# A change to a kernel

A Trainium2 kernel in raw Bass. Each change is traced through the code before it is run; then its result is given, and at the end why.

## The inputs

From the reference program:

~~~python
kernel_name = 'mk_adj_ffn_d1_adj_r2_80bec1'
~~~

The reference program's inputs, by name, type and shape:

~~~text
x: float32 [2048, 512]
adj: float32 [2048, 2048]
L0_gnn_adj_scaling_factor: float32 []
L0_gnn_weight: float32 [512, 512]
L0_gnn_wgt_alpha: float32 []
L0_gnn_act_alpha: float32 []
L0_gnn_act_alpha2: float32 []
L0_ffn_Wr: float32 [512, 16]
L0_ffn_br: float32 [16]
L0_ffn_W1: float32 [16, 512, 512]
L0_ffn_b1: float32 [16, 512]
L0_ffn_g1: float32 [16, 512]
L0_ffn_be1: float32 [16, 512]
L0_ffn_W2: float32 [16, 512, 512]
L0_ffn_b2: float32 [16, 512]
~~~

## The kernel

This version passes the check below. Parts that the changes do not touch are left out, as marked.

~~~python
from contextlib import ExitStack
import numpy as np
import concourse.bass as bass
from concourse import mybir
ALU = mybir.AluOpType
ACT = mybir.ActivationFunctionType
F32 = mybir.dt.float32
F32R = mybir.dt.float32r
I32 = mybir.dt.int32
AX_X = mybir.AxisListType.X
P = 128
N = 2048
D = 512
E = 16
T = N // P
C = D // P
TOP = 2
SLOTS = (TOP * N - E) // P + E
SLOTS += SLOTS % 2
TAB = SLOTS + 6
QUARTERS = 4
TQ = T // QUARTERS
STEPS = T // 2
LN_EPS = 1e-5
MAGIC = 1.5 * 2.0 ** 23
# ... lines 26 to 32 stand in the diff
    COLS[_name] = (_at, _at + _w)
    _at += _w
CONSTS = _at
def constants():
    k = np.zeros((P, CONSTS), np.float32)
    p = np.arange(P)
    def put(name, v):
        a, b = COLS[name]
        k[:, a:b] = v
    put("ident", np.eye(P))
    put("tri", p[:, None] < p[None, :])
    put("ones", 1.0)
    put("iota_row", p[None, :])
    put("iota_slot", np.arange(TAB)[None, :])
# ... lines 47 to 54 stand in the diff
    put("minus_one", -1.0)
    return k
class Chain:
    def __init__(self, eng, sem):
        self.eng, self.sem = eng, sem
        self.base, self.n, self.i, self.per = 0, 0, None, 0
    def link(self, ins):
        self.need(self.mark(ins))
    def mark(self, ins):
        self.n += 1
        ins.then_inc(self.sem, 1)
        return self.base + self.n
    def need(self, at):
        self.eng.wait_ge(self.sem, at if self.i is None else self.i * self.per + at)
    def enter(self, i, per):
        self.base, self.n, self.i, self.per = self.base + self.n, 0, i, per
# ... lines 71 to 77 stand in the diff
        where = [first]
        def place(name, shape, dt):
            size = int(np.prod(shape[1:])) * 4
            t = nc.alloc_sbuf_tensor_at(name, shape, dt, offset=where[0])
            where[0] += (size + 31) // 32 * 32
            assert where[0] <= usable, (name, where[0], usable)
            return t
        def sem(name):
            return ctx.enter_context(nc.semaphore(name))
        k_sb = place("k_sb", [P, CONSTS], F32)
        sc = place("sc", [P, 4], F32)
        g1_sb = place("g1_sb", [P, E * C], F32)
# ... lines 90 to 96 stand in the diff
        stats = place("stats", [P, 4, 6], F32)
        mv = place("mv", [P, T, 2], F32)
        rstd = place("rstd", [P, T, 2], F32)
# ... lines 100 to 107 stand in the diff
        sup = place("sup", [P, T, D], F32R)
        adj_raw = place("adj_raw", [P, 2, 2, D], F32)
        adj_hi = place("adj_hi", [P, 2, 2, D], F32R)
        adj_lo = place("adj_lo", [P, 2, 2, D], F32R)
# ... lines 112 to 114 left out
        end_adj = where[0]
        w_int = place("w_int", [P, C * D], F32R)
        x_sb = place("x_sb", [P, T, D], F32)
        xn = place("xn", [P, 2, D], F32)
        xn_t = place("xn_t", [P, 2, D], F32)
        gw_raw = place("gw_raw", [P, C * D], F32)
        relu_sb = place("relu_sb", [P, 2, D], F32)
# ... lines 122 to 129 stand in the diff
        end_w = where[0]
        where[0] = max(end_w, end_adj)
        ffn0 = where[0]
        xg = place("xg", [P, 2, D], F32)
        xt_hi = place("xt_hi", [P, 2, D], F32R)
        xt_lo = place("xt_lo", [P, 2, D], F32R)
        h_hat = place("h_hat", [P, 2, D], F32)
        g_sb = place("g_sb", [P, 2, D], F32)
# ... lines 138 to 145 stand in the diff
        h_mv = place("h_mv", [P, 2, 2], F32)
        h_rs = place("h_rs", [P, 2, 4], F32)
        hit_row_at = where[0]
        hit_row = place("hit_row", [P, TOP * T, P], F32R)
        assert where[0] <= end_gnn
        where[0] = ffn0
        hit_slot = place("hit_slot", [P, TOP * T * TAB], F32)
        hit_val = place("hit_val", [P, TOP, 3, T * TAB], F32R)
        assert where[0] <= hit_row_at
        ps = ctx.enter_context(nc.psum_tensor("ps", [P, 8, D], F32))
        def const(name):
            a, b = COLS[name]
            return k_sb[:, a:b]
# ... lines 159 to 167 left out
        pool_turn = sem("pool_turn")
# ... lines 169 to 193 left out
        xn_t_ok = sem("xn_t_ok")
        router_mm = sem("router_mm")
        logits_ok = sem("logits_ok")
# ... lines 197 to 202 stand in the diff
        ranks = sem("ranks")
        tok_ok = sem("tok_ok")
        pos_ok = sem("pos_ok")
# ... lines 206 to 211 left out
        raw_in = [sem(f"raw{n}_in") for n in (1, 2)]
        split_hi = [sem(f"split{n}_hi") for n in (1, 2)]
        split_lo = [sem(f"split{n}_lo") for n in (1, 2)]
        gathered = [sem(f"gathered{i}") for i in range(2)]
# ... lines 216 to 222 stand in the diff
        h_hat_ok = sem("h_hat_ok")
        h_tp = sem("h_tp")
        gelu_ok = sem("gelu_ok")
        g_hi_ok = sem("g_hi_ok")
        g_lo_ok = sem("g_lo_ok")
        mm2 = sem("mm2")
        y_ok = sem("y_ok")
        scattered = sem("scattered")
# ... lines 231 to 237 left out
        def h_ps(par):
            return ps[:, 2 + par, :]
        def ht_ps(par):
            return ps[:, 4 + par, :]
        def y_ps(par):
            return ps[:, 6 + par, :]
        def load_plan(eng, j):
            return eng.value_load(plan[0:1, bass.ds(j, 1)], min_val=0, max_val=2 ** 20 - 1)
        def expert_in(word, i):
            return (word >> (4 * i)) & (E - 1)
        def starts_in(word, i):
            return (word >> (16 + i)) & 1
        LOOP0, TRIPS0 = 2, (STEPS - 4) // 2
        @block.sync
        def _(sp):
            sp.dma_start(sc[:, :], scalars).then_inc(scalars_in, 16)
            sp.dma_start(gw_raw[:, :], gnn_w).then_inc(gw_in, 16)
            sp.dma_start(k_sb[:, :], consts).then_inc(consts_in, 16)
# ... lines 256 to 265 left out
            for q in range(QUARTERS):
                for par in range(2):
                    if q:
                        sp.wait_ge(adj_lo_ok, STEPS * q - 1 + par)
                    load_adj(q, par, par)
                with sp.Fori(1, STEPS // 2) as j:
                    for par in range(2):
                        sp.wait_ge(adj_lo_ok, j * 2 + (STEPS * q - 1 + par))
# ... lines 274 to 298 stand in the diff
        def _(pool):
            own = Chain(pool, pool_own)
            pool.dma_start(g1_sb[:, :], g1).then_inc(small_in, 16)
            pool.dma_start(be1_sb[:, :], be1).then_inc(small_in, 16)
            pool.dma_start(br_sb[:, :], br).then_inc(small_in, 16)
# ... lines 304 to 311 stand in the diff
                pool.dma_start(out[N + h * P // 2:N + (h + 1) * P // 2, :], k_sb[h * P // 2:(h + 1) * P // 2, 0:D]
                               ).then_inc(scattered, 16)
            pool.wait_ge(w_var, 1)
            pool.tensor_tensor(small[:, 13:14], small[:, 12:13], neg_half, ALU.pow).then_inc(w_rstd, 1)
            pool.wait_ge(x_var, 1)
            pool.tensor_tensor(rstd[:, :, 0], rstd[:, :, 1], neg_half.to_broadcast([P, T]), ALU.pow).then_inc(x_rstd, 1)
            for t in range(T):
                pool.wait_ge(mid_ok, t + 1)
                own.link(pool.tensor_scalar(rstd[:, t, 1:2], mv[:, t, 1:2], LN_EPS, None, ALU.add))
# ... lines 321 to 337 stand in the diff
            for k in range(TOP):
                pool.tensor_tensor(hit_val[:, k, 0, :].rearrange("p (a s) -> p a s", a=T),
                                   hit_slot[:, k * T * TAB:(k + 1) * T * TAB].rearrange("p (a s) -> p a s", a=T),
                                   const("token_1").unsqueeze(2).to_broadcast([P, T, TAB]), ALU.mult).then_inc(hit_toks, 1)
            pool.wait_ge(tok_ok, 1)
            for s in range(2):
                own.link(pool.tensor_copy(idx_g[:, s:s + 1], tok_i[:, s:s + 1]))
# ... lines 345 to 386 stand in the diff
        @block.scalar
        def _(act):
            def hi_step(par, arrived, before):
                act.wait_ge(adj_in[par], arrived)
                if before is not None:
                    act.wait_ge(adj_mm, before + 1)
                act.activation(adj_hi[:, par, :, :], adj_raw[:, par, :, :], ACT.Copy, scale=small[:, 0:1]).then_inc(adj_hi_ok, 1)
            def g_hi(t, par):
                act.wait_ge(xq_t, t + 1)
                act.activation(xq_hi[:, par, :], side_bank(0, par), ACT.Copy, bias=-MAGIC).then_inc(xq_hi_ok, 1)
            def g_relu(t, par):
# ... lines 398 to 400 left out
                act.activation(relu_sb[:, par, :], side_bank(0, 2 + par), ACT.Relu, scale=small[:, 5:6]).then_inc(relu_ok, 1)
            def finish_xn(t):
# ... lines 403 to 406 left out
                act.activation(xn[:, t % 2, :], x_sb[:, t, :], ACT.Identity, scale=rstd[:, t, 0:1],
                               bias=rstd[:, t, 1:2]).then_inc(xn_ok, 1)
                act.dma_start(out[t * P:(t + 1) * P, :], x_sb[:, t, :]).then_inc(mid_out[t % 2], 16)
                act.wait_ge(xn_ok, t + 1)
                act.dma_start(xn_rows[t * P:(t + 1) * P, :], xn[:, t % 2, :]).then_inc(mid_out[t % 2], 16)
            def finish_t(t):
                act.wait_ge(xn_tp, t + 1)
                act.activation(xn_t[:, t % 2, :], side_bank(t // TQ + 1, t % 2), ACT.Copy).then_inc(xn_t_ok, 1)
            def g_sup(t, par):
                act.wait_ge(sup_round, t + 1)
                act.activation(sup[:, :, :].rearrange("p t d -> p (t d)")[:, bass.ds(t * D, D)], relu_sb[:, par, :],
                               ACT.Copy, bias=-MAGIC).then_inc(sup_ok, 1)
# ... lines 419 to 440 left out
            for q in range(1, QUARTERS):
                t0 = TQ * (q - 1)
                in0 = 16 * (STEPS // 2) * q
                for m in range(STEPS):
                    hi_step(m % 2, in0 + 16 * (m // 2 + 1), STEPS * q + m - 1)
# ... lines 446 to 448 left out
                        finish_xn(t0 + m - 1)
            def split(n, par, arrived):
                act.wait_ge(raw_in[n], arrived)
# ... lines 452 to 466 stand in the diff
                act.wait_ge(x_tp, s + 1)
                act.activation(xt_hi[:, par, :], xt_ps(par), ACT.Copy).then_inc(x_hi_ok, 1)
            def slot_h_hat(s, par):
                act.wait_ge(h_rstd, s + 1)
                act.activation(h_hat[:, par, :], h_ps(par), ACT.Identity, scale=h_rs[:, par, 0:1],
                               bias=h_rs[:, par, 1:2]).then_inc(h_hat_ok, 1)
# ... lines 473 to 479 stand in the diff
                act.wait_ge(mid_out[i], 16 * T)
            act.wait_ge(pos_ok, 1)
            for t in range(T, 2 * T):
                ins = act.activation(hit_row[:, t, :], const("iota_row"), ACT.Square, scale=-1.0, bias=pos_row[:, t:t + 1])
            ins.then_inc(row_hits, 1)
            act.wait_ge(row_hits, 1)
            rows_2 = hit_row[:, T:, :].rearrange("p a b -> p (a b)")
            act.activation(rows_2, rows_2.bitcast(F32), ACT.Relu, scale=-1.0, bias=const("ones")[:, 0:1]).then_inc(row_hits, 1)
            act.preload_act_table(ACT.Gelu)
            act.wait_ge(table_ok, 1)
            word = load_plan(act, 0)
            live = act.value_load(pairs[0:1, 0:1], min_val=1, max_val=SLOTS // 2)
            slot_x_hi(0, 0)
            slot_x_hi(1, 1)
# ... lines 494 to 517 stand in the diff
            link = own.link
            dve.wait_ge(scalars_in, 16)
            link(dve.reciprocal(small[:, 0:4], sc[:, 0:4]))
            link(dve.tensor_scalar(small[:, 4:5], sc[:, 0:1], sc[:, 3:4], 1.0 / N_ACT, ALU.mult, ALU.mult))
            link(dve.tensor_scalar(small[:, 6:7], sc[:, 2:3], 1.0 / N_ACT, None, ALU.mult))
            link(dve.tensor_scalar(small[:, 7:8], sc[:, 1:2], 1.0 / N_WGT, None, ALU.mult))
            link(dve.tensor_tensor(small[:, 5:6], small[:, 6:7], small[:, 7:8], ALU.mult))
            dve.wait_ge(gw_in, 16)
            for c in range(C):
                ins = dve.bn_stats(stats[:, c, :], gw_raw[:, c * D:(c + 1) * D])
            link(ins)
            dve.bn_aggr(small[:, 8:10], stats[:, :, :].rearrange("p a b -> p (a b)")).then_inc(w_means, 1)
# ... lines 530 to 533 left out
            dve.tensor_tensor(small[:, 15:16], small[:, 14:15], small[:, 9:10], ALU.add).then_inc(w_means, 1)
            dve.wait_ge(w_sums, 2)
            dve.tensor_scalar(small[:, 12:13], side_bank(0, 1)[:, 0:1], D * D / (D * D - 1.0) / P, None,
                              ALU.mult).then_inc(w_var, 1)
            for t in range(T):
                if t % 4 == 0:
                    dve.wait_ge(x_in[t // 4], 16)
                ins = dve.bn_stats(stats[:, t % 4, :], x_sb[:, t, :])
                if t % 4 == 3:
                    link(ins)
                    for u in range(4):
                        ins = dve.bn_aggr(mv[:, t - 3 + u, :], stats[:, u, :])
                    link(ins)
            dve.tensor_scalar(rstd[:, :, 1], mv[:, :, 1], LN_EPS, None, ALU.add).then_inc(x_var, 1)
# ... lines 548 to 551 left out
            dve.tensor_scalar(w_int[:, :], gw_raw[:, :], MAGIC, MAGIC, ALU.add, ALU.subtract).then_inc(w_ready, 1)
# ... lines 553 to 565 left out
            def round_x(par):
                dve.tensor_scalar(xq[:, par, :], xq[:, par, :], N_ACT, MAGIC, ALU.mult, ALU.add).then_inc(xq_ready, 1)
            def x_lo(t, par):
                dve.wait_ge(xq_hi_ok, t + 1)
                dve.scalar_tensor_tensor(xq_lo[:, par, :], side_bank(0, par), MAGIC, xq_hi[:, par, :].bitcast(F32),
                                         ALU.subtract, ALU.subtract).then_inc(xq_lo_ok, 1)
# ... lines 572 to 577 left out
            def lo_step(par, n):
                dve.wait_ge(adj_hi_ok, n)
                dve.scalar_tensor_tensor(adj_lo[:, par, :, :].rearrange("p a b -> p (a b)"),
                                         adj_raw[:, par, :, :].rearrange("p a b -> p (a b)"), small[:, 0:1],
                                         adj_hi[:, par, :, :].rearrange("p a b -> p (a b)").bitcast(F32),
                                         ALU.mult, ALU.subtract).then_inc(adj_lo_ok, 1)
# ... lines 584 to 625 left out
            def split(n, par, ready):
                dve.wait_ge(split_hi[n], ready)
                dve.tensor_tensor(w_lo[:, n, par * C * D:(par + 1) * C * D], w_raw[:, n, par, :],
                                  w_hi[:, n, par * C * D:(par + 1) * C * D].bitcast(F32), ALU.subtract).then_inc(split_lo[n], 1)
            def add_gnn(t):
                dve.scalar_tensor_tensor(x_sb[:, t, :], acc_bank(t // TQ, t % TQ), small[:, 4:5], x_sb[:, t, :],
                                         ALU.mult, ALU.add).then_inc(acc_read, 1)
            def statistics(t):
                dve.wait_ge(acc_read, t + 1)
                link(dve.bn_stats(stats[:, t % 4, :], x_sb[:, t, :]))
                dve.bn_aggr(mv[:, t, :], stats[:, t % 4, :]).then_inc(mid_ok, 1)
            def add_br(t):
# ... lines 638 to 647 stand in the diff
                            add_gnn(t)
                    if m < TQ:
                        statistics(t0 + m)
                    if 3 <= m < 3 + TQ:
                        add_br(t0 + m - 3)
            dve.wait_ge(adj_mm, STEPS * QUARTERS + 1)
            for t in range(T - TQ, T):
                add_gnn(t)
# ... lines 656 to 668 stand in the diff
            add_br(T - 1)
            dve.wait_ge(small_in, 64)
            dve.wait_ge(logits_ok, T)
            def te(i):
                return rt[:, i, :].rearrange("p (t e) -> p t e", e=E)
# ... lines 674 to 683 left out
            dve.tensor_tensor(te(0), logits[:, :, :], over_e(v16(0)), ALU.subtract).then_inc(exp_in, 1)
# ... lines 685 to 697 left out
            dve.tensor_tensor(et(7).rearrange("p e t -> p t e"), te(4), te(6), ALU.add).then_inc(picked, 1)
# ... lines 699 to 711 left out
                                   const("full_tiles").unsqueeze(1).to_broadcast([P, E, E]), ALU.is_gt))
# ... lines 713 to 737 left out
            dve.tensor_tensor(hit_slot[:, :].rearrange("p (a s) -> p a s", a=A),
                              const("iota_slot").unsqueeze(1).to_broadcast([P, A, TAB]),
                              pos_slot.unsqueeze(2).to_broadcast([P, A, TAB]), ALU.is_equal).then_inc(slot_hits, 1)
            dve.wait_ge(slot_hits, 1)
            for k in range(TOP):
# ... lines 743 to 745 left out
                half = hit_slot[:, k * T * TAB:(k + 1) * T * TAB]
                for n, v in ((1, rt[:, 13, k * T:(k + 1) * T]), (2, rt[:, 13, 32 + k * T:32 + (k + 1) * T])):
                    ins = dve.tensor_tensor(hit_val[:, k, n, :].rearrange("p (a s) -> p a s", a=T),
                                            half.rearrange("p (a s) -> p a s", a=T),
                                            v.unsqueeze(2).to_broadcast([P, T, TAB]), ALU.mult)
                ins.then_inc(hits_ok, 1)
            slot_f = rt[:, 11, 0:TAB]
            started = rt[:, 0:4, :].rearrange("p a b -> p (a b)")[:, 0:TAB * E].rearrange("p (s e) -> p s e", e=E)
            link(dve.tensor_tensor(started, const("iota_slot").unsqueeze(2).to_broadcast([P, TAB, E]),
# ... lines 755 to 762 stand in the diff
            new = rt[:, 11, 64:64 + TAB]
            not_last = rt[:, 11, 128:128 + TAB]
            link(dve.tensor_scalar(not_last, slot_f, float(E - 1), None, ALU.is_lt))
            link(dve.memset(new, 0.0))
            link(dve.tensor_tensor(new[:, 0:TAB - 1], slot_f[:, 1:TAB], slot_f[:, 0:TAB - 1], ALU.not_equal))
            link(dve.tensor_tensor(new[:, 0:TAB - 1], new[:, 0:TAB - 1], not_last[:, 1:TAB], ALU.mult))
            starts = rt[:, 12, 0:TAB]
            PAIRS = SLOTS // 2
# ... lines 771 to 790 left out
            link(dve.tensor_scalar(rt[:, 10, 0:TAB], tab[:, 0, :], 0.0, const("dump_row_1"), ALU.is_equal, ALU.mult))
            link(dve.scalar_tensor_tensor(scat_i[:, :], tab[:, 0, :], -1.0, rt[:, 10, 0:TAB], ALU.add, ALU.add))
            link(dve.tensor_copy(rt[:, 10, 128:128 + TAB], tab[:, 1, :]))
            dve.tensor_tensor(gate[:, 1:TAB + 1], rt[:, 10, 128:128 + TAB], tab[:, 2, :], ALU.add).then_inc(table_ok, 1)
            def slot_x_lo(s, par):
                dve.wait_ge(x_hi_ok, s + 1)
                dve.tensor_tensor(xt_lo[:, par, :], xt_ps(par), xt_hi[:, par, :].bitcast(F32), ALU.subtract).then_inc(x_lo_ok, 1)
            def slot_stats(s, par):
# ... lines 799 to 805 stand in the diff
                    dve.wait_ge(split_hi[n], e + 2)
# ... lines 807 to 815 stand in the diff
            slot_x_lo(1, 1)
            slot_stats(0, 0)
            slot_x_lo(2, 0)
# ... lines 819 to 844 stand in the diff
            ones = const("ones")
            pe.wait_ge(consts_in, 16)
            for i, col in ((0, 8), (1, 15)):
                pe.wait_ge(w_means, i + 1)
                pe.matmul(side_bank(0, i)[:, 0:1], ones, small[:, col:col + 1], start=True, stop=True).then_inc(w_sums, 1)
            def transpose_x(t, par):
                pe.wait_ge(xq_ready, t + 1)
                for c in range(C):
                    ins = pe.transpose(side_bank(0, par)[:, c * P:(c + 1) * P], xq[:, par, c * P:(c + 1) * P], ident)
                ins.then_inc(xq_t, 1)
            def support(t, par):
# ... lines 856 to 858 left out
                for part in (xq_hi, xq_lo):
                    for c in range(C):
                        ins = pe.matmul(side_bank(0, 2 + par), part[:, par, c * P:(c + 1) * P],
                                        w_int[:, c * D:(c + 1) * D],
                                        start=part is xq_hi and c == 0, stop=part is xq_lo and c == C - 1)
                ins.then_inc(sup_mm, 1)
            sup_flat = sup[:, :, :].rearrange("p t d -> p (t d)")
            def step(q, m, par, n, first=False, last=False):
                pe.wait_ge(adj_lo_ok, n)
                for k in range(2):
                    for i in range(TQ):
                        for part in (adj_hi, adj_lo):
                            ins = pe.matmul(acc_bank(q, i), part[:, par, k, i * P:(i + 1) * P],
# ... lines 872 to 874 left out
                ins.then_inc(adj_mm, 1)
            pe.sem_inc(adj_mm, 1)
# ... lines 877 to 899 left out
            def finish_t(t):
# ... lines 901 to 903 left out
                for c in range(C):
                    ins = pe.transpose(side_bank(t // TQ + 1, t % 2)[:, c * P:(c + 1) * P],
                                       xn[:, t % 2, c * P:(c + 1) * P], ident)
                ins.then_inc(xn_tp, 1)
            def router(t):
# ... lines 909 to 911 left out
                for c in range(C):
                    ins = pe.matmul(side_bank(t // TQ + 1, 2 + t % 2)[:, 0:E], xn_t[:, t % 2, c * P:(c + 1) * P],
                                    wr_sb[:, c * E:(c + 1) * E], start=c == 0, stop=c == C - 1)
                ins.then_inc(router_mm, 1)
# ... lines 916 to 938 left out
            pe.matmul(ps[:, 1, 0:E * T], ones, chosen, start=True, stop=True).then_inc(ranks, 1)
            for k in range(TOP):
# ... lines 941 to 944 left out
                for t in range(T):
                    ins = pe.matmul(ps[:, 2, 0:3 * TAB].rearrange("p (n s) -> p n s", n=3), hit_row[:, k * T + t, :],
                                    hit_val[:, k, :, t * TAB:(t + 1) * TAB],
                                    start=k == 0 and t == 0, stop=k == TOP - 1 and t == T - 1)
            ins.then_inc(table_mm, 1)
            def rows_t(s, par, landed):
                pe.wait_ge(gathered[par], landed)
# ... lines 952 to 999 stand in the diff
    import concourse.bacc as bacc
    from concourse.bass_utils import run_bass_kernel_spmd
    def chunked(w):
        w = np.asarray(w)
        w = w.reshape(-1, C, P, w.shape[-1]).transpose(0, 2, 1, 3)
        return np.ascontiguousarray(w.reshape(-1, C * w.shape[-1]))
    def rows(v):
        return np.ascontiguousarray(np.broadcast_to(v, (P, v.size)))
# ... lines 1008 to 1010 left out
    ins = {
# ... lines 1012 to 1019 left out
        "g1": by_hidden[0],
        "be1": by_hidden[1],
        "w2": chunked(L0_ffn_W2),
        "b2": np.asarray(L0_ffn_b2),
        "consts": constants(),
    }
    nc = bacc.Bacc("TRN2", target_bir_lowering=False, num_devices=1)
# ... lines 1027 to 1033 stand in the diff
~~~

## The check

Each version is built for the chip and then run in the instruction-level simulator with its race detector on. The run must end, and the outputs must be finite and agree with the reference within bounds. A version can fail by a data race, a semaphore race, a deadlock, NaN or inf, wrong values, a read of memory that it has not written, or a refusal by the build. The simulator fills memory that was never written with NaN and refuses most reads of bytes that still belong to an earlier tile. The race detector takes semaphore waits and drains, with what follows from them, as order. Queue order serves between TensorE's matmuls and transposes, except in the row-tile case below; on another engine it does not order a compute instruction's write after an earlier compute instruction's read, whatever the distance. It also counts as data races, when nothing orders them, two engines on one PSUM bank and 32-partition quadrant, reads included; two matmuls from different row tiles of one tiling mode into one bank and quadrant; and two Pool instructions in which different Q7 cores both read or both write the same 16 partitions, the cores being counted from each operand's start partition. A wait on an engine's compute instruction covers its earlier compute instructions. Most reads of SBUF or PSUM bytes last written under another tensor's name are refused, padding included.

## Change 1, to the kernel above

~~~diff
--- before.py
+++ after.py
@@ -26,7 +26,7 @@
 N_ACT = 15.0
 N_WGT = 7.0
 _WIDTHS = [("ident", P), ("tri", P), ("ones", P), ("iota_row", P), ("iota_slot", TAB), ("iota_e", E),
-           ("full_tiles", E), ("token_1", T), ("is_bias1", 1), ("is_bias2", 1), ("dump_row_1", 1),
+           ("full_tiles", E), ("token_1", T), ("two_rows", 1), ("dump_row_1", 1),
            ("scan_keep", E * T), ("neg_half", 1), ("minus_one", 1)]
 COLS, _at = {}, 0
 for _name, _w in _WIDTHS:
@@ -47,8 +47,7 @@
     put("iota_e", np.arange(E)[None, :])
     put("full_tiles", P * np.arange(E)[None, :])
     put("token_1", P * np.arange(T)[None, :] + p[:, None] + 1)
-    put("is_bias1", np.where(p < 64, p % 32, 1000)[:, None])
-    put("is_bias2", np.where(p >= 64, p % 32, 1000)[:, None])
+    put("two_rows", (p < 2)[:, None])
     put("dump_row_1", (N + p + 1)[:, None])
     put("scan_keep", np.tile((np.arange(T) > 0).astype(np.float32), E)[None, :])
     put("neg_half", -0.5)
@@ -71,7 +70,7 @@
     def leave(self, trips):
         assert self.n == self.per, (self.n, self.per)
         self.base, self.n, self.i = self.base + trips * self.per, 0, None
-def gnn_moe_program(nc, x, adj_t, gnn_w, scalars, wr, br, w1, b1, g1, be1, w2, b2, consts, xn_rows, out):
+def gnn_moe_program(nc, x, adj_t, gnn_w, scalars, wr, br, w1, b1, g1, be1, w2, b2, consts, xn_rows, bias_dram, out):
     with ExitStack() as ctx:
         usable = nc.sbuf_usable_end
         first = (nc.sbuf_base + 31) // 32 * 32
@@ -90,7 +89,9 @@
         be1_sb = place("be1_sb", [P, E * C], F32)
         br_sb = place("br_sb", [P, E], F32)
         wr_sb = place("wr_sb", [P, C * E], F32)
-        bias_sb = place("bias_sb", [P, D], F32R)
+        bias_hi = place("bias_hi", [P, D], F32R)
+        bias_lo = place("bias_lo", [P, D], F32R)
+        two_rows = place("two_rows", [P, P], F32R)
         w_raw = place("w_raw", [P, 2, 2, C * D], F32)
         logits = place("logits", [P, T, E], F32)
         small = place("small", [P, 64], F32)
@@ -100,8 +101,6 @@
         tok_i = place("tok_i", [P, TAB], I32)
         scat_i = place("scat_i", [P, TAB], I32)
         gate = place("gate", [P, TAB + 1], F32)
-        sel1_col = place("sel1_col", [P, TAB], F32)
-        sel2_col = place("sel2_col", [P, TAB], F32)
         plan = place("plan", [P, SLOTS // 2], I32)
         pairs = place("pairs", [P, 1], I32)
         end_fixed = where[0]
@@ -122,8 +121,8 @@
         rt = place("rt", [P, 14, E * T], F32)
         rv = place("rv", [P, 16, 32], F32)
         b_raw = place("b_raw", [P, D], F32)
-        b_hi = place("b_hi", [P, D], F32R)
         end_gnn = where[0]
+        bias_row = [place(f"bias_row{n}", [P, 4 * D], F32R) for n in (1, 2)]
         where[0] = end_fixed
         w_hi = place("w_hi", [P, 2, 2 * C * D], F32R)
         w_lo = place("w_lo", [P, 2, 2 * C * D], F32R)
@@ -138,8 +137,6 @@
         gt_hi = place("gt_hi", [P, 2, D], F32R)
         gt_lo = place("gt_lo", [P, 2, D], F32R)
         y_sb = place("y_sb", [P, 2, D], F32)
-        sel1 = place("sel1", [P, 2, P], F32R)
-        sel2 = place("sel2", [P, 2, P], F32R)
         idx_g = place("idx_g", [P, 2], I32)
         idx_s = place("idx_s", [P, 2], I32)
         h_stats = place("h_stats", [P, 2, 6], F32)
@@ -197,6 +194,7 @@
         mid_out = [sem(f"mid_out{i}") for i in range(2)]
         bias_in = sem("bias_in")
         bias_ok = sem("bias_ok")
+        bias_out = sem("bias_out")
         exp_in = sem("exp_in")
         exp_ok = sem("exp_ok")
         picked = sem("picked")
@@ -216,7 +214,9 @@
         x_tp = sem("x_tp")
         x_hi_ok = sem("x_hi_ok")
         x_lo_ok = sem("x_lo_ok")
-        sel_ok = sem("sel_ok")
+        bias_zero = sem("bias_zero")
+        idx_ok = sem("idx_ok")
+        rows_ok = sem("rows_ok")
         mm1 = sem("mm1")
         h_var = sem("h_var")
         h_rstd = sem("h_rstd")
@@ -274,25 +274,33 @@
                         load_adj(q, j * 2 + par, par)
             w_dram = (w1, w2)
             HALF = C * D // 2
-            def load_layer(n, at, par):
+            def load_layer(n, e, at, par, ring):
+                sp.dma_start(bias_row[n][0:2, ring].bitcast(F32), bias_dram[n, e]).then_inc(raw_in[n], 16)
                 for h in range(2):
                     sp.dma_start(w_raw[:, n, par, h * HALF:(h + 1) * HALF],
                                  w_dram[n][at, h * HALF:(h + 1) * HALF]).then_inc(raw_in[n], 16)
             def load_static(n, e):
                 if e >= 1:
-                    sp.wait_ge(raw_in[n], e * 32)
+                    sp.wait_ge(raw_in[n], e * 48)
                 if e >= 2:
                     sp.wait_ge(split_lo[n], e - 1)
-                load_layer(n, slice(e * P, (e + 1) * P), e % 2)
+                load_layer(n, e, slice(e * P, (e + 1) * P), e % 2, slice(e % 4 * D, (e % 4 + 1) * D))
+            sp.wait_ge(bias_ok, 1)
+            for n in range(2):
+                for h, half in enumerate((bias_hi, bias_lo)):
+                    sp.dma_start(bias_dram[n, :, h, :], half[32 * n:32 * n + E, :].bitcast(F32)).then_inc(bias_out, 16)
+            sp.wait_ge(bias_out, 64)
+            sp.wait_ge(bias_zero, 2)
             for n, e in ((0, 0), (1, 0), (0, 1), (1, 1), (0, 2)):
                 load_static(n, e)
             with sp.Fori(1, E // 2 - 1) as j:
                 for n, ahead in ((1, 0), (0, 1), (1, 1), (0, 2)):
-                    sp.wait_ge(raw_in[n], j * 64 + 32 * ahead)
+                    sp.wait_ge(raw_in[n], j * 96 + 48 * ahead)
                     sp.sem_inc(sp_turn, 1)
                     sp.wait_ge(split_lo[n], j * 2 + (ahead - 1))
                     sp.sem_inc(sp_turn, 1)
-                    load_layer(n, bass.ds(j * 2 * P + ahead * P, P), ahead % 2)
+                    load_layer(n, bass.ds(j * 2 + ahead, 1), bass.ds(j * 2 * P + ahead * P, P), ahead % 2,
+                               bass.ds(((j * 2 + ahead) & 3) * D, D))
             for n, e in ((1, E - 2), (0, E - 1), (1, E - 1)):
                 load_static(n, e)
         @block.gpsimd
@@ -304,8 +312,10 @@
             pool.dma_start(wr_sb[:, :], wr).then_inc(small_in, 16)
             neg_half = const("neg_half")
             own.link(pool.memset(b_raw[:, :], 0.0))
-            for base, b in ((0, b1), (32, b1), (64, b2), (96, b2)):
+            for base, b in ((0, b1), (32, b2)):
                 pool.dma_start(b_raw[base:base + E, :], b).then_inc(bias_in, 16)
+            for row in bias_row:
+                pool.memset(row[:, :], 0.0).then_inc(bias_zero, 1)
             neg_half = const("neg_half")
             pool.wait_ge(consts_in, 16)
             for h in range(2):
@@ -321,17 +331,10 @@
                 own.link(pool.tensor_tensor(rstd[:, t, 0:1], rstd[:, t, 1:2], neg_half, ALU.pow))
                 own.link(pool.tensor_tensor(rstd[:, t, 1:2], mv[:, t, 0:1], rstd[:, t, 0:1], ALU.mult))
                 pool.tensor_scalar(rstd[:, t, 1:2], rstd[:, t, 1:2], -1.0, None, ALU.mult).then_inc(mid_rstd, 1)
-            def select(dst, par, col, s):
-                return pool.tensor_copy(dst[:, par, :], col[:, bass.ds(s, 1)].to_broadcast([P, P]))
             def gather(par):
                 return pool.indirect_dma_start(
                     xg[:, par, :], None, xn_rows,
                     bass.IndirectOffsetOnAxis(ap=idx_g[:, par:par + 1], axis=0)).then_inc(gathered[par], 16)
-            def slot_rstd(par):
-                own.link(pool.tensor_scalar(h_rs[:, par, 2:3], h_mv[:, par, 1:2], LN_EPS, None, ALU.add))
-                own.link(pool.tensor_tensor(h_rs[:, par, 0:1], h_rs[:, par, 2:3], neg_half, ALU.pow))
-                own.link(pool.tensor_tensor(h_rs[:, par, 3:4], h_mv[:, par, 0:1], h_rs[:, par, 0:1], ALU.mult))
-                pool.tensor_tensor(h_rs[:, par, 1:2], h_rs[:, par, 3:4], const("minus_one"), ALU.mult).then_inc(h_rstd, 1)
             for i in range(2):
                 pool.wait_ge(mid_out[i], 16 * T)
             pool.wait_ge(slot_hits, 1)
@@ -345,42 +348,44 @@
                 gather(s)
             pool.wait_ge(table_ok, 1)
             pool.wait_ge(scattered, 32)
-            select(sel1, 0, sel1_col, 0).then_inc(sel_ok, 1)
-            select(sel1, 1, sel1_col, 1).then_inc(sel_ok, 1)
-            select(sel2, 0, sel2_col, 0).then_inc(sel_ok, 1)
             for s in range(2, 5):
                 pool.wait_ge(x_tp, s - 1)
                 own.link(pool.tensor_copy(idx_g[:, s % 2:s % 2 + 1], tok_i[:, s:s + 1]))
                 gather(s % 2)
-                if s == 4:
-                    select(sel1, 0, sel1_col, 2).then_inc(sel_ok, 1)
-                if s >= 3:
-                    pool.wait_ge(h_var, s - 2)
-                    slot_rstd(s - 3)
             live = pool.value_load(pairs[0:1, 0:1], min_val=1, max_val=SLOTS // 2)
-            with pool.Fori(0, SLOTS // 2) as j:
+            def fetch(s, par):
+                pool.wait_ge(x_tp, s + 4)
+                pool.sem_inc(pool_turn, 1)
+                own.link(pool.tensor_copy(idx_g[:, 1 - par:2 - par], tok_i[:, bass.ds(s + 5, 1)]))
+                pool.sem_inc(pool_turn, 1)
+                gather(1 - par)
+            def give(n, par):
+                own.link(pool.tensor_copy(idx_s[:, par:par + 1], scat_i[:, bass.ds(n, 1)]))
+                pool.wait_ge(y_ok, n + 3)
+                pool.wait_ge(scattered, n * 16 + 32)
+                pool.sem_inc(pool_turn, 1)
+                pool.indirect_dma_start(
+                    out, bass.IndirectOffsetOnAxis(ap=idx_s[:, par:par + 1], axis=0),
+                    y_sb[:, par, :], None, compute_op=ALU.add).then_inc(scattered, 16)
+            fetch(0, 0)
+            fetch(1, 1)
+            give(0, 0)
+            with pool.Fori(1, SLOTS // 2) as j:
                 with pool.If(j < live):
-                    own.enter(j, 2 * 5)
+                    own.enter(j - 1, 2 * 2)
                     for par in range(2):
                         s = j * 2 + par
-                        pool.wait_ge(x_tp, s + 4)
-                        pool.sem_inc(pool_turn, 1)
-                        own.link(pool.tensor_copy(idx_g[:, 1 - par:2 - par], tok_i[:, bass.ds(s + 5, 1)]))
-                        pool.sem_inc(pool_turn, 1)
-                        gather(1 - par)
-                        select(sel1, 1 - par, sel1_col, s + 3).then_inc(sel_ok, 1)
-                        select(sel2, 1 - par, sel2_col, s + 1).then_inc(sel_ok, 1)
-                        pool.wait_ge(h_var, s + 3)
-                        pool.sem_inc(pool_turn, 1)
-                        slot_rstd(par)
-                        own.link(pool.tensor_copy(idx_s[:, par:par + 1], scat_i[:, bass.ds(s, 1)]))
-                        pool.wait_ge(y_ok, s + 3)
-                        pool.wait_ge(scattered, s * 16 + 32)
-                        pool.sem_inc(pool_turn, 1)
-                        pool.indirect_dma_start(
-                            out, bass.IndirectOffsetOnAxis(ap=idx_s[:, par:par + 1], axis=0),
-                            y_sb[:, par, :], None, compute_op=ALU.add).then_inc(scattered, 16)
+                        fetch(s, par)
+                        give(s - 1, 1 - par)
                     own.leave(0)
+            pool.tensor_copy(idx_s[:, 1:2], scat_i[:, bass.ds(live * 2 - 1, 1)]).then_inc(idx_ok, 1)
+            pool.wait_ge(idx_ok, 1)
+            pool.wait_ge(y_ok, live * 2 + 2)
+            pool.wait_ge(scattered, live * 32 + 16)
+            pool.sem_inc(pool_turn, 1)
+            pool.indirect_dma_start(
+                out, bass.IndirectOffsetOnAxis(ap=idx_s[:, 1:2], axis=0),
+                y_sb[:, 1, :], None, compute_op=ALU.add).then_inc(scattered, 16)
             pool.wait_ge(scattered, live * 32 + 32)
             for par in range(2):
                 pool.wait_ge(gathered[par], live * 16 + 16 * (3 - par))
@@ -452,15 +457,15 @@
                 act.activation(w_hi[:, n, par * C * D:(par + 1) * C * D], w_raw[:, n, par, :], ACT.Copy).then_inc(split_hi[n], 1)
             act.wait_ge(adj_mm, STEPS * QUARTERS + 1)
             act.wait_ge(small_in, 64)
-            split(0, 0, 32)
+            split(0, 0, 48)
             for t in range(T - TQ, T):
                 finish_xn(t)
                 if t > T - TQ:
                     finish_t(t - 1)
                 if t == T - TQ:
-                    split(0, 1, 64)
+                    split(0, 1, 96)
             finish_t(T - 1)
-            split(1, 0, 32)
+            split(1, 0, 48)
             act.wait_ge(exp_in, 1)
             act.activation(rt[:, 1, :], rt[:, 0, :], ACT.Exp).then_inc(exp_ok, 1)
             def slot_x_hi(s, par):
@@ -473,7 +478,7 @@
             def split_next(n, e, start):
                 with act.If(start == 1):
                     at = bass.ds(((e + 1) & 1) * (C * D), C * D)
-                    act.wait_ge(raw_in[n], e * 32 + 64)
+                    act.wait_ge(raw_in[n], e * 48 + 96)
                     act.activation(w_hi[:, n, at], w_raw[:, n, :, :].rearrange("p a n -> p (a n)")[:, at],
                                    ACT.Copy).then_inc(split_hi[n], 1)
             for i in range(2):
@@ -494,24 +499,27 @@
             slot_h_hat(0, 0)
             slot_x_hi(2, 0)
             split_next(0, expert_in(word, 1), starts_in(word, 1))
-            with act.Fori(0, SLOTS // 2) as j:
+            def slot(s, par, word):
+                e_s, e_a = expert_in(word, par), expert_in(word, par + 2)
+                act.wait_ge(h_tp, s + 1)
+                for c in range(C):
+                    ins = act.activation(g_sb[:, par, c * P:(c + 1) * P], ht_ps(par)[:, c * P:(c + 1) * P],
+                                         ACT.Gelu, scale=g1_sb[:, bass.ds(e_s * C + c, 1)],
+                                         bias=be1_sb[:, bass.ds(e_s * C + c, 1)])
+                ins.then_inc(gelu_ok, 1)
+                act.wait_ge(gelu_ok, s + 1)
+                act.activation(gt_hi[:, par, :], g_sb[:, par, :], ACT.Copy).then_inc(g_hi_ok, 1)
+                slot_h_hat(s + 1, 1 - par)
+                slot_x_hi(s + 3, 1 - par)
+                split_next(1, e_s, starts_in(word, par))
+                split_next(0, e_a, starts_in(word, par + 2))
+            slot(0, 0, word)
+            slot(1, 1, word)
+            with act.Fori(1, SLOTS // 2) as j:
                 with act.If(j < live):
                     word = load_plan(act, j)
                     for par in range(2):
-                        s = j * 2 + par
-                        e_s, e_a = expert_in(word, par), expert_in(word, par + 2)
-                        act.wait_ge(h_tp, s + 1)
-                        for c in range(C):
-                            ins = act.activation(g_sb[:, par, c * P:(c + 1) * P], ht_ps(par)[:, c * P:(c + 1) * P],
-                                                 ACT.Gelu, scale=g1_sb[:, bass.ds(e_s * C + c, 1)],
-                                                 bias=be1_sb[:, bass.ds(e_s * C + c, 1)])
-                        ins.then_inc(gelu_ok, 1)
-                        act.wait_ge(gelu_ok, s + 1)
-                        act.activation(gt_hi[:, par, :], g_sb[:, par, :], ACT.Copy).then_inc(g_hi_ok, 1)
-                        slot_h_hat(s + 1, 1 - par)
-                        slot_x_hi(s + 3, 1 - par)
-                        split_next(0, e_a, starts_in(word, par + 2))
-                        split_next(1, e_s, starts_in(word, par))
+                        slot(j * 2 + par, par, word)
         @block.vector
         def _(dve):
             own = Chain(dve, dve_own)
@@ -638,10 +646,17 @@
                 dve.wait_ge(router_mm, t + 1)
                 dve.tensor_tensor(logits[:, t, :], side_bank(t // TQ + 1, 2 + t % 2)[:, 0:E], br_sb[:, :],
                                   ALU.add).then_inc(logits_ok, 1)
+            def split_bias():
+                dve.wait_ge(bias_in, 32)
+                link(dve.tensor_copy(bias_hi[:, :], b_raw[:, :]))
+                dve.tensor_tensor(bias_lo[:, :], b_raw[:, :], bias_hi[:, :].bitcast(F32), ALU.subtract).then_inc(bias_ok, 1)
+                dve.tensor_copy(two_rows[:, :], const("two_rows").to_broadcast([P, P])).then_inc(rows_ok, 1)
             for q in range(1, QUARTERS):
                 t0 = TQ * (q - 1)
                 for m in range(STEPS):
                     lo_step(m % 2, STEPS * q + m + 1)
+                    if q == 1 and m == STEPS - 1:
+                        split_bias()
                     if m == 0:
                         dve.wait_ge(adj_mm, STEPS * q + 1)
                         for t in range(t0, t0 + TQ):
@@ -656,13 +671,6 @@
                 statistics(t)
             split(0, 0, 1)
             add_br(T - 4)
-            dve.wait_ge(bias_in, 64)
-            link(dve.tensor_copy(b_hi[:, :], b_raw[:, :]))
-            for base in (0, 64):
-                dve.tensor_copy(bias_sb[base:base + 32, :], b_hi[base:base + 32, :].bitcast(F32))
-                ins = dve.tensor_tensor(bias_sb[base + 32:base + 64, :], b_raw[base + 32:base + 64, :],
-                                        b_hi[base + 32:base + 64, :].bitcast(F32), ALU.subtract)
-            ins.then_inc(bias_ok, 1)
             add_br(T - 3)
             split(0, 1, 2)
             add_br(T - 2)
@@ -755,8 +763,6 @@
                                    v16(13).unsqueeze(1).to_broadcast([P, TAB, E]), ALU.is_ge))
             link(dve.tensor_reduce(slot_f, started, AX_X, ALU.add))
             link(dve.tensor_scalar(slot_f, slot_f, -1.0, None, ALU.add))
-            link(dve.tensor_scalar(sel1_col[:, :], slot_f, const("is_bias1"), None, ALU.is_equal))
-            link(dve.tensor_scalar(sel2_col[:, :], slot_f, const("is_bias2"), None, ALU.is_equal))
             dve.wait_ge(table_mm, 1)
             tab = ps[:, 2, 0:3 * TAB].rearrange("p (n s) -> p n s", n=3)
             dve.tensor_scalar(tok_i[:, :], tab[:, 0, :], -1.0, 0.0, ALU.add, ALU.max).then_inc(tok_ok, 1)
@@ -799,7 +805,10 @@
                 dve.wait_ge(mm1, s + 1)
                 link(dve.bn_stats(h_stats[:, par, :], h_ps(par)))
                 dve.sem_inc(dve_turn, 1)
-                dve.bn_aggr(h_mv[:, par, :], h_stats[:, par, :]).then_inc(h_var, 1)
+                link(dve.bn_aggr(h_mv[:, par, :], h_stats[:, par, :]))
+                link(dve.tensor_scalar(h_rs[:, par, 0:1], h_mv[:, par, 1:2], LN_EPS, -0.5, ALU.add, ALU.pow))
+                dve.scalar_tensor_tensor(h_rs[:, par, 1:2], h_mv[:, par, 0:1], -1.0, h_rs[:, par, 0:1], ALU.mult, ALU.mult
+                                         ).then_inc(h_rstd, 1)
             def split_next(n, e, start):
                 with dve.If(start == 1):
                     at = bass.ds(((e + 1) & 1) * (C * D), C * D)
@@ -807,9 +816,19 @@
                     dve.tensor_tensor(w_lo[:, n, at], w_raw[:, n, :, :].rearrange("p a n -> p (a n)")[:, at],
                                       w_hi[:, n, at].bitcast(F32), ALU.subtract).then_inc(split_lo[n], 1)
             def gated(n, par):
-                dve.wait_ge(mm2, n)
-                dve.wait_ge(scattered, n * 16)
-                dve.tensor_scalar(y_sb[:, par, :], y_ps(par), gate[:, bass.ds(n, 1)], None, ALU.mult).then_inc(y_ok, 1)
+                dve.wait_ge(mm2, n + 1)
+                dve.wait_ge(scattered, n * 16 + 16)
+                dve.tensor_scalar(y_sb[:, par, :], y_ps(par), gate[:, bass.ds(n + 1, 1)], None, ALU.mult).then_inc(y_ok, 1)
+            def slot(s, par, word):
+                dve.wait_ge(g_hi_ok, s + 1)
+                dve.tensor_tensor(gt_lo[:, par, :], g_sb[:, par, :], gt_hi[:, par, :].bitcast(F32),
+                                  ALU.subtract).then_inc(g_lo_ok, 1)
+                if not isinstance(s, int) or s >= 1:
+                    gated(s - 1, 1 - par)
+                slot_x_lo(s + 3, 1 - par)
+                split_next(1, expert_in(word, par), starts_in(word, par))
+                slot_stats(s + 2, par)
+                split_next(0, expert_in(word, par + 2), starts_in(word, par + 2))
             word = load_plan(dve, 0)
             live = dve.value_load(pairs[0:1, 0:1], min_val=1, max_val=SLOTS // 2)
             slot_x_lo(0, 0)
@@ -819,26 +838,16 @@
             slot_stats(1, 1)
             split_next(0, expert_in(word, 1), starts_in(word, 1))
             dve.sem_inc(y_ok, 2)
-            with dve.Fori(0, SLOTS // 2) as j:
+            slot(0, 0, word)
+            slot(1, 1, word)
+            with dve.Fori(1, SLOTS // 2) as j:
                 with dve.If(j < live):
-                    own.enter(j, 2)
+                    own.enter(j - 1, 2 * 3)
                     word = load_plan(dve, j)
                     for par in range(2):
-                        s = j * 2 + par
-                        dve.wait_ge(g_hi_ok, s + 1)
-                        dve.tensor_tensor(gt_lo[:, par, :], g_sb[:, par, :], gt_hi[:, par, :].bitcast(F32),
-                                          ALU.subtract).then_inc(g_lo_ok, 1)
-                        if par == 0:
-                            with dve.If(j > 0):
-                                gated(s, 1)
-                        else:
-                            gated(s, 0)
-                        slot_x_lo(s + 3, 1 - par)
-                        slot_stats(s + 2, par)
-                        split_next(0, expert_in(word, par + 2), starts_in(word, par + 2))
-                        split_next(1, expert_in(word, par), starts_in(word, par))
+                        slot(j * 2 + par, par, word)
                     own.leave(0)
-            gated(live * 2, 1)
+            gated(live * 2 - 1, 1)
         @block.tensor
         def _(pe):
             ident = const("ident")
@@ -952,48 +961,51 @@
                 for c in range(C):
                     ins = pe.transpose(xt_ps(par)[:, c * P:(c + 1) * P], xg[:, par, c * P:(c + 1) * P], ident)
                 ins.then_inc(x_tp, 1)
-            def layer(dst, n, par, e, act_hi, act_lo, sel, done):
-                pe.matmul(dst, sel[:, par, :], bias_sb[:, :], start=True, stop=False)
+            def layer(dst, n, par, e, act_hi, act_lo, done):
+                pe.matmul(dst, two_rows[:, :], bias_row[n][:, bass.ds((e & 3) * D, D)], start=True, stop=False)
                 for c in range(C):
                     at = bass.ds((e & 1) * (C * D) + c * D, D)
                     pe.matmul(dst, act_hi[:, par, c * P:(c + 1) * P], w_hi[:, n, at], start=False, stop=False)
                     pe.matmul(dst, act_lo[:, par, c * P:(c + 1) * P], w_hi[:, n, at], start=False, stop=False)
                     ins = pe.matmul(dst, act_hi[:, par, c * P:(c + 1) * P], w_lo[:, n, at], start=False, stop=c == C - 1)
                 ins.then_inc(done, 1)
+            def layer_1(s, par, e):
+                pe.wait_ge(x_lo_ok, s + 1)
+                pe.wait_ge(split_lo[0], e + 1)
+                layer(h_ps(par), 0, par, e, xt_hi, xt_lo, mm1)
+            def layer_2(s, par, e):
+                pe.wait_ge(g_lo_ok, s + 1)
+                pe.wait_ge(split_lo[1], e + 1)
+                pe.wait_ge(y_ok, s + 1)
+                layer(y_ps(par), 1, par, e, gt_hi, gt_lo, mm2)
+            def slot(s, par, e_before, e_ahead, landed):
+                pe.wait_ge(h_hat_ok, s + 1)
+                for c in range(C):
+                    ins = pe.transpose(ht_ps(par)[:, c * P:(c + 1) * P], h_hat[:, par, c * P:(c + 1) * P], ident)
+                ins.then_inc(h_tp, 1)
+                if e_before is not None:
+                    layer_2(s - 1, 1 - par, e_before)
+                rows_t(s + 3, 1 - par, landed)
+                layer_1(s + 2, par, e_ahead)
+            pe.wait_ge(rows_ok, 1)
             pe.wait_ge(table_ok, 1)
             rows_t(0, 0, 16)
             rows_t(1, 1, 16)
-            e_1 = expert_in(load_plan(pe, 0), 1)
+            word = load_plan(pe, 0)
             live = pe.value_load(pairs[0:1, 0:1], min_val=1, max_val=SLOTS // 2)
-            pe.wait_ge(x_lo_ok, 1)
-            pe.wait_ge(split_lo[0], 1)
-            pe.wait_ge(sel_ok, 3)
-            pe.wait_ge(bias_ok, 1)
-            layer(h_ps(0), 0, 0, 0, xt_hi, xt_lo, sel1, mm1)
+            layer_1(0, 0, 0)
             rows_t(2, 0, 32)
-            pe.wait_ge(x_lo_ok, 2)
-            pe.wait_ge(split_lo[0], e_1 + 1)
-            layer(h_ps(1), 0, 1, e_1, xt_hi, xt_lo, sel1, mm1)
-            with pe.Fori(0, SLOTS // 2) as j:
+            layer_1(1, 1, expert_in(word, 1))
+            slot(0, 0, None, expert_in(word, 2), 32)
+            slot(1, 1, expert_in(word, 0), expert_in(word, 3), 48)
+            with pe.Fori(1, SLOTS // 2) as j:
                 with pe.If(j < live):
+                    before = expert_in(load_plan(pe, j - 1), 1)
+                    word = load_plan(pe, j)
                     for par in range(2):
-                        s = j * 2 + par
-                        pe.wait_ge(h_hat_ok, s + 1)
-                        for c in range(C):
-                            ins = pe.transpose(ht_ps(par)[:, c * P:(c + 1) * P], h_hat[:, par, c * P:(c + 1) * P], ident)
-                        ins.then_inc(h_tp, 1)
-                        rows_t(s + 3, 1 - par, j * 16 + (32 + 16 * par))
-                        if par == 0:
-                            word = load_plan(pe, j)
-                        e_s, e_a = expert_in(word, par), expert_in(word, par + 2)
-                        pe.wait_ge(x_lo_ok, s + 3)
-                        pe.wait_ge(split_lo[0], e_a + 1)
-                        pe.wait_ge(sel_ok, s * 2 + 4)
-                        layer(h_ps(par), 0, par, e_a, xt_hi, xt_lo, sel1, mm1)
-                        pe.wait_ge(g_lo_ok, s + 1)
-                        pe.wait_ge(split_lo[1], e_s + 1)
-                        pe.wait_ge(y_ok, s + 1)
-                        layer(y_ps(par), 1, par, e_s, gt_hi, gt_lo, sel2, mm2)
+                        slot(j * 2 + par, par, expert_in(word, 0) if par else before, expert_in(word, par + 2),
+                             j * 16 + (32 + 16 * par))
+            layer_2(live * 2 - 1, 1, E - 1)
 _OUT_ROWS = N + P
 def kernel(x, adj, L0_gnn_adj_scaling_factor, L0_gnn_weight, L0_gnn_wgt_alpha, L0_gnn_act_alpha, L0_gnn_act_alpha2,
            L0_ffn_Wr, L0_ffn_br, L0_ffn_W1, L0_ffn_b1, L0_ffn_g1, L0_ffn_be1, L0_ffn_W2, L0_ffn_b2):
@@ -1027,7 +1039,8 @@
     aps = {n: nc.dram_tensor(f"in_{n}", a.shape, mybir.dt.from_np(a.dtype), kind="ExternalInput").ap()
            for n, a in ins.items()}
     xn_rows = nc.dram_tensor("xn_rows", [N, D], F32, kind="Internal").ap()
+    bias_dram = nc.dram_tensor("bias_dram", [2, E, 2, D], F32, kind="Internal").ap()
     out = nc.dram_tensor("out", [_OUT_ROWS, D], F32, kind="ExternalOutput").ap()
-    gnn_moe_program(nc, xn_rows=xn_rows, out=out, **aps)
+    gnn_moe_program(nc, xn_rows=xn_rows, bias_dram=bias_dram, out=out, **aps)
     r = run_bass_kernel_spmd(nc, [{f"in_{n}": a for n, a in ins.items()}], core_ids=[0])
     return r.results[0]["out"][:N]
~~~

### Trace

1. Hunks, in order.
- Constants: `is_bias1/2` leave, `two_rows` (p < 2) arrives.
- Chain and signature: `bias_dram` added.
- SBUF: `bias_sb`, `b_hi`, `sel1_col`, `sel2_col`, `sel1`, `sel2` leave; `bias_hi`, `bias_lo`, `two_rows` and two `bias_row` of [P, 4*D] arrive, the latter after `end_gnn`.
- Semaphores: `bias_out`, `bias_zero`, `idx_ok`, `rows_ok` added; `sel_ok` gone.
- Sync: bias bounce through DRAM, `raw_in` 32 to 48 per layer.
- Pool: two bias DMAs, two memsets, `fetch`/`give` with scatter one slot late, loop from 1.
- Scalar: 48-counts, `slot`, split order 1 then 0.
- Vector: `split_bias`, rstd moved here, `gated(n)` renumbered, `slot`.
- Tensor: one bias matmul from `bias_row`; layer 2 of s-1 runs in slot s.
- Host: `bias_dram`.

2. Does it fit? SLOTS = 31+16 = 47, made 48; TAB = 54. CONSTS = 874 words, 3520 B padded. The fixed part: 3520+32+256+256+64+256+2048+2048+512+32768+1024+256+96+128+128+224+224+224+96+32 = 44192. Then sup 32768 and adj 24576; lines 112-114 are left out, and three [P,2,D] buffers (xq, xq_hi, xq_lo) would be 12288, so `end_adj` = 113824. Next 61440 (w_int to relu_sb), rt 14336, rv 2048, b_raw 2048: `end_gnn` = 193696. Two rows of 8192 end at 210080. The Trainium skill puts the usable part near 208 KiB, 212992 B. About 2.9 KB is spare, less the base. It fits on these figures, but not by much.

3. Do the moved aliases collide? `hit_row` now starts at 146784 instead of 148832, so it reaches into x_sb at t = 12 rather than 13. It ends at 163168, below `end_gnn`; `hit_val` ends at 141472, below it. The scalar half is written after `mid_out[i], 16 * T`, which covers every read of x_sb and xn by the output DMAs. The lines writing the other half are left out. `idx_g` at 146592 is written by Pool after the same wait.

4. Bias values. b1 lies at partitions 0..15, b2 at 32..47; `half[32 * n:32 * n + E, :]` matches. hi and lo go to `bias_dram[n, :, h, :]`, so `bias_dram[n, e]` is two rows, landing on partitions 0 and 1. `two_rows` is one on p < 2, giving hi + lo. The other 126 rows are memset to zero, and `sp.wait_ge(bias_zero, 2)` precedes the loads. `bias_out` receives 4 x 16 = 64, so no DRAM read starts early. `rows_ok` is awaited before the first layer; Vector's read of the constant follows `w_sums`, which Tensor raises after `consts_in`.

5. Could waiting for `bias_ok` stall Sync? It comes after all adjacency loads have been issued; Vector gives it at q = 1, m = 7, needing `bias_in` 32 from two early Pool DMAs. No cycle there.

6. raw_in counts. Three DMAs, 48 per expert. e = 1 waits 48; e = 2 waits 96 and `split_lo` 1. Loop j = 1: (1,2) waits 96, (0,3) 144, (1,3) 144, (0,4) 192; j = 6 ends at (0,14), then (1,14), (0,15), (1,15). Each set has landed before the next shares the semaphore. Scalar's `e * 48 + 96` is e + 2 sets, including the bias.

7. Can a ring quarter be overwritten while read? Expert e reuses e-4's quarter. Its load waits `split_lo` >= e-1, so e-2 is split. That split overwrites e-4's w_lo; for n = 1 it follows `gated(s - 1)`, hence mm2 = s, hence e-4's last layer; for n = 0 it follows `slot_stats`, with mm1 >= s+3. For e = 4, n = 0, the prologue split follows mm1 >= 2. Ordered.

8. Deferred layer 2: does Scalar overwrite w_hi[1] too soon? Expert e_s-1 last uses its half in layer_2(s-1), which Tensor now issues in slot s. Scalar's `split_next(1, e_s, ...)` comes after `slot_x_hi(s + 3, 1 - par)`, waiting x_tp >= s+4. That increment is on rows_t(s+3), issued after layer_2(s-1); Tensor's matmuls complete in order. This is the line that closes it. For n = 0 the last use, layer_1(s+1), is a slot earlier.

9. Other reuse. gelu(s) overwrites g_sb after h_tp s+1; layer_2(s-2) in slot s-1 had waited g_lo_ok s-1, so both readers are done, and gt_hi likewise. xt_ps: rows_t(s+3) follows layer_1(s+1), which waited x_lo_ok s+2. h_ps: layer_1(s+2) follows h_hat_ok s+1. h_rs and h_mv: `slot_stats(s + 2)` waits mm1 s+3, behind h_hat_ok s+1. Each rstd step that reads its predecessor is linked.

10. Chain counts. Pool: one link in `fetch`, one in `give`, times two = 4, `2 * 2`. Vector: three per slot = 6, `2 * 3`. With i = j-1 the first trip adds zero. The assertion in `leave` holds.

11. Numbers over slots. Tensor slot 0: rows_t(3,1,32); slot 1: rows_t(4,0,48), layer_2(0); j = 1: rows_t(5,1,48), rows_t(6,0,64). Gathers reach these: fetch(s) issues s+5, last 2*live+4, at most 52 in 54 columns. y_ok is 2, and gated(n) makes it n+3. layer_2(s-1) needs s, satisfied by gated(s-3). gated(n) needs scattered 16n+16, that is scatter n-2. The last: y_ok 2*live+2, scattered 32*live+16, end 32*live+32. `idx_s` column 1 was read by scatter 2*live-3, covered by the preceding `give`.

12. Is there a cycle? gated(s-1) needs give(s-3), which follows fetch(s-2), needing x_tp s+2 from Tensor slot s-2. Weights with one slot per expert: the split of (0,s+3) needs its load, behind (1,s+2), needing split_lo[1] >= s+1, made in slot s-1. No cycle. Last layer 2 uses E-1: `slot_f` counts starts passed, so the last live slot is expert 15.

13. Operands. In the Sync loop the source `bias_dram[n, bass.ds(...)]` is [1,2,D] against a [2,D] destination: same element count, but the printed lines do not show whether the builder accepts it. The Trainium skill does not say. The Pool memset of an F32R tile is in the same position. `bitcast(F32)` avoids a casting DMA on Sync.

14. Weighing. No race, miscount or stall was found. The riskiest access is the w_hi[1] overwrite in step 8, closed by the x_tp wait ahead of it. Residual risk is a refusal by the build over space or the extra dimension. A pass is forecast.

Verdict before the run: it passes the check (chance of passing: 80 in 100).

### Result

The version was refused by the build.

~~~text
AssertionError: memset: ap has dtype dt.float32r, which MEMSET cannot write (the compiler back end fails NEFF generation with NCC_IXCG864, an ISA check); memset a float32 bitcast of the access pattern instead, ap.bitcast(dt.float32), which fills it with the constant's float32 bits (a float32r matmul truncates the low 12 mantissa bits of whatever the tile holds)
  line 1044, in kernel: gnn_moe_program(nc, xn_rows=xn_rows, bias_dram=bias_dram, out=out, **aps)
  line 306, in gnn_moe_program: @block.gpsimd
  line 318, in _: pool.memset(row[:, :], 0.0).then_inc(bias_zero, 1)
~~~

## Trying a fix

Step 13 left open the Pool memset of an F32R tile. The message refuses exactly that at line 318: `row[:, :]` of each `bias_row` is float32r, a dtype that MEMSET cannot write. The repair must write the same zeros through a float32 view.

~~~diff
--- before.py
+++ after.py
@@ -316,5 +316,5 @@
                 pool.dma_start(b_raw[base:base + E, :], b).then_inc(bias_in, 16)
             for row in bias_row:
-                pool.memset(row[:, :], 0.0).then_inc(bias_zero, 1)
+                pool.memset(row[:, :].bitcast(F32), 0.0).then_inc(bias_zero, 1)
             neg_half = const("neg_half")
             pool.wait_ge(consts_in, 16)
~~~

The view names the same bytes, and zero has the same bits in both dtypes, so `bias_zero`, counts and space stay unchanged. No other printed memset writes a float32r tile. The placements and the Sync block were traced before line 318, which speaks for the space total and for the [1,2,D] DMA source. What remains is a fault in the later blocks or at run time: the `pow` now on Vector, register use on Tensor, or a race between the rearranged slots. Chance of passing: 77 in 100.

The patched version was refused by the build.

~~~text
DOES NOT COMPILE: (TensorScalarPtr: I-2366)Source Kernel "kernel:"File "kernel.py",line 809 [INTERNAL_ERROR] [NCC_IXCG864] ISA check failed
 6# 0x000055B9AF0BC59B in bin/walrus_driver
[cut]
~~~

### A second try, on top of the first

The first fault is gone: the run passes the refused memset, and a fault that it hid shows. The message, cut in its stack list, names `TensorScalarPtr` at line 809 and "ISA check failed". Counting from the hunk at 805, line 809 is the `tensor_scalar` with `ALU.add, ALU.pow` in Vector's `slot_stats`, which the change brought in. The message does not name the operand at fault. `pow` is the likely one: every other printed `pow` is a Pool `tensor_tensor` with `neg_half`, even where Vector adds `LN_EPS`. The repair must supply rstd by a form that builds, keeping `h_rstd` per slot. Pool's former `slot_rstd` does; the late layer 2, late scatter and bias ring remain. Both chain counts must follow.

~~~diff
--- before.py
+++ after.py
@@ -332,4 +332,11 @@
                 own.link(pool.tensor_tensor(rstd[:, t, 1:2], mv[:, t, 0:1], rstd[:, t, 0:1], ALU.mult))
                 pool.tensor_scalar(rstd[:, t, 1:2], rstd[:, t, 1:2], -1.0, None, ALU.mult).then_inc(mid_rstd, 1)
+            def slot_rstd(n, par):
+                pool.wait_ge(h_var, n + 1)
+                pool.sem_inc(pool_turn, 1)
+                own.link(pool.tensor_scalar(h_rs[:, par, 2:3], h_mv[:, par, 1:2], LN_EPS, None, ALU.add))
+                own.link(pool.tensor_tensor(h_rs[:, par, 0:1], h_rs[:, par, 2:3], neg_half, ALU.pow))
+                own.link(pool.tensor_tensor(h_rs[:, par, 3:4], h_mv[:, par, 0:1], h_rs[:, par, 0:1], ALU.mult))
+                pool.tensor_tensor(h_rs[:, par, 1:2], h_rs[:, par, 3:4], const("minus_one"), ALU.mult).then_inc(h_rstd, 1)
             def gather(par):
                 return pool.indirect_dma_start(
@@ -353,4 +360,6 @@
                 own.link(pool.tensor_copy(idx_g[:, s % 2:s % 2 + 1], tok_i[:, s:s + 1]))
                 gather(s % 2)
+                if s >= 3:
+                    slot_rstd(s - 3, s - 3)
             live = pool.value_load(pairs[0:1, 0:1], min_val=1, max_val=SLOTS // 2)
             def fetch(s, par):
@@ -369,12 +378,15 @@
                     y_sb[:, par, :], None, compute_op=ALU.add).then_inc(scattered, 16)
             fetch(0, 0)
+            slot_rstd(2, 0)
             fetch(1, 1)
+            slot_rstd(3, 1)
             give(0, 0)
             with pool.Fori(1, SLOTS // 2) as j:
                 with pool.If(j < live):
-                    own.enter(j - 1, 2 * 2)
+                    own.enter(j - 1, 2 * 5)
                     for par in range(2):
                         s = j * 2 + par
                         fetch(s, par)
+                        slot_rstd(s + 2, par)
                         give(s - 1, 1 - par)
                     own.leave(0)
@@ -806,8 +818,5 @@
                 link(dve.bn_stats(h_stats[:, par, :], h_ps(par)))
                 dve.sem_inc(dve_turn, 1)
-                link(dve.bn_aggr(h_mv[:, par, :], h_stats[:, par, :]))
-                link(dve.tensor_scalar(h_rs[:, par, 0:1], h_mv[:, par, 1:2], LN_EPS, -0.5, ALU.add, ALU.pow))
-                dve.scalar_tensor_tensor(h_rs[:, par, 1:2], h_mv[:, par, 0:1], -1.0, h_rs[:, par, 0:1], ALU.mult, ALU.mult
-                                         ).then_inc(h_rstd, 1)
+                dve.bn_aggr(h_mv[:, par, :], h_stats[:, par, :]).then_inc(h_var, 1)
             def split_next(n, e, start):
                 with dve.If(start == 1):
@@ -843,5 +852,5 @@
             with dve.Fori(1, SLOTS // 2) as j:
                 with dve.If(j < live):
-                    own.enter(j - 1, 2 * 3)
+                    own.enter(j - 1, 2)
                     word = load_plan(dve, j)
                     for par in range(2):
~~~

Every restored instruction stood in the passing kernel. Pool has five links per slot and Vector one, so `2 * 5` and 2 match `leave`. Slot s makes rstd s+2 after `h_var` s+3, whose `mm1` follows `h_hat_ok` s+1, so `h_rs` and `h_mv` are free. Waiting ahead of `give` makes no cycle: the statistics need only scatters up to s-3. The risk is a further fault in the rearranged slots, at the build or in the race detector. Chance of passing: 82 in 100.

The patched version passed the check.

The run confirms that both refusals are gone and that the check passes; the patched version was not run on a chip. The two patches together cure both faults. That `pow` is the operation at fault remains a likely reading, since the last patch removed the add, the `pow` and the following product from Vector together. It gives up one part of the change, rstd on Vector, and restores the handover from Vector to Pool through `h_var`.

## Why change 1 failed

The deciding rule for the first fault is the builder's: a memset must not have a float32r output operand. It is raised while the Pool block is traced, so capacity, semaphore counts and loop order play no part in it. Before the change the printed memsets, `pool.memset(b_raw[:, :], 0.0)` and `dve.memset(new, 0.0)`, wrote F32 tiles, and the F32R tiles whose writers are printed were filled by compute instructions.

The second rule is the compiler back end's: it checks each instruction's encoding, and it refused the fused add and `pow` that the change gave to Vector. The printed lines point to `pow` as the likely part. Before the change Vector only took the statistics, and Pool's `slot_rstd` did the rest with `neg_half` as a tensor operand, so no printed Vector line used `pow`.

Zero has no mantissa bits to lose, so partitions 2 to 127 still add nothing to the bias product.

On a chip. The build refuses this version, so no program exists and nothing reaches a chip.

The trace in hindsight. Step 13 reached the memset and left it open, while step 4 had already taken the fill as accepted. Step 14 then dropped it, naming only "space or the extra dimension" as the build's risk. The printed code gave a reason to weigh it higher: the same change puts `bitcast(F32)` on the Sync DMA that fills `bias_row` and leaves it off the memset.

The second fault was missed. On the rstd code, step 9 checked the reuse of its tiles and the links between its steps, and step 10 counted the links. Neither asked whether Vector may run `pow`, although the change moved it there from Pool.

The other open item in step 13, `bias_dram[n, e]` with a one-element `bass.ds` in the loop, did no harm: the patched version keeps that DMA and passes. The placements of step 2 are also kept and fit. Step 3 has one false figure: on step 2's assumption about lines 112-114, `hit_row` started at 146720 before the change, not at 148832, because the fixed part also grew by 2112 bytes. Its move from t = 13 to t = 12 of x_sb still holds, since x_sb moved up as well.

The patched version passed with the race detector on, which bears out the order of the deferred layer 2 in step 8. The Vector order of rstd in step 9 and the chain counts of step 10 were never run, because the last patch replaced them.

To carry over. When a change adds a memset, compare the destination tile's declared dtype with what MEMSET may write: a float32r access pattern is refused, and the cure that the message names is a float32 bitcast of it. When a change moves an operation to another engine, look for the same operation on that engine in code that passes; if there is none, count it as a risk. An operand legality question left open in a trace belongs among the risks weighed at the end.
